# Tail of the routed-expert block loop: gate-first projections, a two-engine evacuation of the closing block, and filler matmuls

A Trainium2 kernel in raw Bass, reviewed for correctness before it was run.

## The reference

~~~python
import numpy as np
import jax
import jax.numpy as jnp
def _softmax(x, axis=-1):
    return jax.nn.softmax(x, axis=axis)
def _gelu(x):
    return jax.nn.gelu(x, approximate=True)
def _silu(x):
    return jax.nn.silu(x)
def _sigmoid(x):
    return jax.nn.sigmoid(x)
def _layernorm(x, axis=-1, eps=1e-05):
    m = jnp.mean(x, axis=axis, keepdims=True)
    v = jnp.var(x, axis=axis, keepdims=True)
    return (x - m) / jnp.sqrt(v + eps)
def _scatter_add(tgt, idx, src, axis=0):
    return tgt.at[idx].add(src)
def _segment_sum(src, seg, n):
    return jax.ops.segment_sum(src, seg, n)
kernel_name = 'mk_xattn_ffn_d1_seqx_r4_2a9f97'
def setup_inputs(seed: int=0):
    np.random.seed(seed)
    _w = jnp.asarray
    def _rec_inputs():
        import jax
        import jax.numpy as jnp
        _rk = jax.random.key(seed)
        x = 0.5 + 0.2887 * jax.random.normal(jax.random.fold_in(_rk, 1), (4, 512, 512), jnp.float32)
        _lenS = 512 - jax.random.randint(jax.random.fold_in(_rk, 7), (4,), 0, max(1, 512 // 4) + 1, jnp.int32)
        _lenS2 = 512 - jax.random.randint(jax.random.fold_in(_rk, 8), (4,), 0, max(1, 512 // 4) + 1, jnp.int32)
        _ctx_512P = jax.random.normal(jax.random.fold_in(_rk, 11), (4, 16, 128), jnp.float32)
        _ctx_512c = jax.random.dirichlet(jax.random.fold_in(_rk, 511), 0.3 * jnp.ones((16,), jnp.float32), (4, 512))
        _ctx_512t = jnp.einsum('bsk,bkd->bsd', _ctx_512c, _ctx_512P)
        _ctx_512t = _ctx_512t * jax.lax.rsqrt(jnp.mean(jnp.square(_ctx_512t)) + 1e-12) * 0.953939
        ctx_512 = -0.000392918 + 0.999932 * (_ctx_512t + 0.3 * jax.random.normal(jax.random.fold_in(_rk, 611), (4, 512, 128), jnp.float32))
        return (x, ctx_512)
    x, ctx_512 = _rec_inputs()
    def _L0_xattn_setup():
        import jax, jax.numpy as jnp
        import numpy as np
        B, N, D = (16, 512, 128)
        H = 4
        TOP_K_RATIO = 0.3
        key = jax.random.key(seed)
        k1, k2, k3, k4 = jax.random.split(key, 4)
        h = jax.random.normal(k1, (B, N, D), dtype=jnp.float32)
        adj_raw = jax.random.uniform(k2, (B, N, N), dtype=jnp.float32)
        lim = 1.0 / np.sqrt(D)
        Wq = jax.random.uniform(k3, (D, D), minval=-lim, maxval=lim, dtype=jnp.float32)
        Wk = jax.random.uniform(k4, (D, D), minval=-lim, maxval=lim, dtype=jnp.float32)
        gamma_raw = jnp.float32(-0.85)
        return {'h': h, 'adj_raw': adj_raw, 'Wq': Wq, 'Wk': Wk, 'gamma_raw': gamma_raw}
    _L0_xattn_all = _L0_xattn_setup()
    _L0_xattn_in = {k: v for k, v in _L0_xattn_all.items() if k in ('Wq', 'Wk', 'gamma_raw')}
    del _L0_xattn_all
    def _L0_ffn_setup():
        import jax, jax.numpy as jnp
        import numpy as np
        B, S, H, I, E, TOP_K, NS = (2, 512, 512, 352, 8, 2, 2)
        SI = I * NS
        INIT = 0.02
        key = jax.random.key(seed)
        ks = jax.random.split(key, 9)
        f32 = jnp.float32
        return {'hidden_states': jax.random.normal(ks[0], (B, S, H), f32), 'router_w': jax.random.normal(ks[1], (E, H), f32) * INIT, 'gate_w': jax.random.normal(ks[2], (E, H, I), f32) * INIT, 'up_w': jax.random.normal(ks[3], (E, H, I), f32) * INIT, 'down_w': jax.random.normal(ks[4], (E, I, H), f32) * INIT, 's_gate_w': jax.random.normal(ks[5], (H, SI), f32) * INIT, 's_gate_b': jnp.zeros((SI,), f32), 's_up_w': jax.random.normal(ks[6], (H, SI), f32) * INIT, 's_up_b': jnp.zeros((SI,), f32), 's_down_w': jax.random.normal(ks[7], (SI, H), f32) * INIT, 's_down_b': jnp.zeros((H,), f32)}
    _L0_ffn_all = _L0_ffn_setup()
    _L0_ffn_in = {k: v for k, v in _L0_ffn_all.items() if k in ('router_w', 'gate_w', 'up_w', 'down_w', 's_gate_w', 's_gate_b', 's_up_w', 's_up_b', 's_down_w', 's_down_b')}
    del _L0_ffn_all
    return {'x': x, 'ctx_512': ctx_512, 'L0_xattn_Wq': _L0_xattn_in['Wq'], 'L0_xattn_Wk': _L0_xattn_in['Wk'], 'L0_xattn_gamma_raw': _L0_xattn_in['gamma_raw'], 'L0_ffn_router_w': _L0_ffn_in['router_w'], 'L0_ffn_gate_w': _L0_ffn_in['gate_w'], 'L0_ffn_up_w': _L0_ffn_in['up_w'], 'L0_ffn_down_w': _L0_ffn_in['down_w'], 'L0_ffn_s_gate_w': _L0_ffn_in['s_gate_w'], 'L0_ffn_s_gate_b': _L0_ffn_in['s_gate_b'], 'L0_ffn_s_up_w': _L0_ffn_in['s_up_w'], 'L0_ffn_s_up_b': _L0_ffn_in['s_up_b'], 'L0_ffn_s_down_w': _L0_ffn_in['s_down_w'], 'L0_ffn_s_down_b': _L0_ffn_in['s_down_b']}
def reference(x, ctx_512, L0_xattn_Wq, L0_xattn_Wk, L0_xattn_gamma_raw, L0_ffn_router_w, L0_ffn_gate_w, L0_ffn_up_w, L0_ffn_down_w, L0_ffn_s_gate_w, L0_ffn_s_gate_b, L0_ffn_s_up_w, L0_ffn_s_up_b, L0_ffn_s_down_w, L0_ffn_s_down_b):
    import jax
    import jax.numpy as jnp
    def _L0_xattn_ref(h, adj_raw, Wq, Wk, gamma_raw):
        import jax, jax.numpy as jnp
        import numpy as np
        B, N, D = (16, 512, 128)
        H = 4
        TOP_K_RATIO = 0.3
        b, n, dm = h.shape
        d = dm // H
        Q = (h @ Wq.T).reshape(b, n, H, d).transpose(0, 2, 1, 3)
        K = (h @ Wk.T).reshape(b, n, H, d).transpose(0, 2, 1, 3)
        sim = jnp.einsum('bhnd,bhmd->bnm', Q, K) / (jnp.sqrt(jnp.float32(d)) * H)
        k = max(1, int(n * TOP_K_RATIO))
        topk_vals = jax.lax.top_k(sim, k)[0]
        threshold = topk_vals[:, :, -1:]
        sparse_mask = (sim >= threshold).astype(sim.dtype)
        A_learned = jax.nn.sigmoid(sim) * sparse_mask
        A_learned = (A_learned + jnp.swapaxes(A_learned, -1, -2)) * 0.5
        gamma = jax.nn.sigmoid(gamma_raw)
        return (1.0 - gamma) * adj_raw + gamma * A_learned
    def _L0_ffn_ref(hidden_states, router_w, gate_w, up_w, down_w, s_gate_w, s_gate_b, s_up_w, s_up_b, s_down_w, s_down_b):
        import jax, jax.numpy as jnp
        import numpy as np
        B, S, H, I, E, TOP_K, NS = (2, 512, 512, 352, 8, 2, 2)
        SI = I * NS
        INIT = 0.02
        b, s, h = hidden_states.shape
        x = hidden_states.reshape(-1, h)
        T = x.shape[0]
        num_experts = router_w.shape[0]
        logits = x @ router_w.T
        probs = jax.nn.softmax(logits.astype(jnp.float32), axis=-1)
        topk_w, topk_idx = jax.lax.top_k(probs, TOP_K)
        topk_w = topk_w / jnp.sum(topk_w, axis=-1, keepdims=True)
        combine = jnp.zeros((T, num_experts), probs.dtype)
        combine = combine.at[jnp.arange(T)[:, None], topk_idx].add(topk_w)
        def expert_step(acc, ws):
            gw, uw, dw, ce = ws
            out = jax.nn.silu(x @ gw) * (x @ uw) @ dw
            return (acc + ce[:, None].astype(out.dtype) * out, None)
        moe_out, _ = jax.lax.scan(expert_step, jnp.zeros_like(x), (gate_w, up_w, down_w, combine.T))
        shared = jax.nn.silu(x @ s_gate_w + s_gate_b) * (x @ s_up_w + s_up_b) @ s_down_w + s_down_b
        return (moe_out + shared).reshape(b, s, h)
    x = x + _L0_xattn_ref(ctx_512, _layernorm(x, axis=-1), L0_xattn_Wq, L0_xattn_Wk, L0_xattn_gamma_raw)
    x = x + _L0_ffn_ref(_layernorm(x, axis=-1), L0_ffn_router_w, L0_ffn_gate_w, L0_ffn_up_w, L0_ffn_down_w, L0_ffn_s_gate_w, L0_ffn_s_gate_b, L0_ffn_s_up_w, L0_ffn_s_up_b, L0_ffn_s_down_w, L0_ffn_s_down_b)
    return x
_drawn_inputs = setup_inputs
def setup_inputs(seed=0):
    import zlib
    import numpy as np
    out = dict(_drawn_inputs(seed))
    spreads = {'L0_ffn_s_gate_b': (0.0, 0.681),
     'L0_ffn_s_up_b': (0.0, 0.681),
     'L0_ffn_s_down_b': (0.0, 0.1)}
    factors = {}
    for name, (base, spread) in spreads.items():
        noise = np.random.default_rng([zlib.crc32(name.encode()), seed]).standard_normal(out[name].shape)
        drawn = base * np.exp(spread * noise) if base else spread * noise
        out[name] = jnp.asarray(drawn.astype(out[name].dtype))
    for name, factor in factors.items():
        out[name] = (out[name] * factor).astype(out[name].dtype)
    return out
~~~

## The kernel before

This version passed the check below.

Parts that the change does not touch are left out, as marked.

~~~python
from contextlib import ExitStack
import concourse.bass as bass
from concourse import mybir
F32 = mybir.dt.float32
F16 = mybir.dt.float16
I32 = mybir.dt.int32
U32 = mybir.dt.uint32
ALU = mybir.AluOpType
ACT = mybir.ActivationFunctionType
AX = mybir.AxisListType
P = 128
NB, S, D = 4, 512, 512
TB = S // P
NT = NB * TB
T = NB * S
C = 128
KD = D // P
E, TOPK = 8, 2
I = 352
SI = 704
HEADS = 4
EPS = 1e-5
KTH = int(S * 0.3)
WIN = 8
MIDDLE = KTH - WIN / 2 - 0.5
PROBES = 4
MAX_ACT_TILES = 3
START_Z = 0.52
SLOPE = 185.0
UNIT = 2.0 ** -10
WIDE = 9.0e-4
HALF_BITS = 0x1FBD1DF5
XS, WS, HS = 16.0, 64.0, 4.0
XW = XS * WS
HW = HS * WS
DOWN_ROWS = [0, 128, I - P]
DOWN_ZERO = [0, 0, 2 * P - (I - P)]
SH_ROWS = [0, 128, 256, 384, 512, SI - P]
SH_TAIL = SI - 5 * P
SH_ZERO = [0, 0, 0, 0, 0, P - SH_TAIL]
DC, SC = len(DOWN_ROWS), len(SH_ROWS)
GU = 2 * I
GU_HI, GU_LO = 0, KD * GU
DN_HI, DN_LO = 2 * KD * GU, 2 * KD * GU + DC * D
EW = DN_LO + DC * D
SH = (E - 2) * EW
SG_HI, SG_LO = SH, SH + KD * 2 * SI
SD_HI, SD_LO = SH + 2 * KD * 2 * SI, SH + 2 * KD * 2 * SI + SC * D
BLOCKS = T * TOPK // P + E - 1
SURE = 33
HEAD_BLOCKS = 21
GROUP = 8
TABLE_AT = {3: (0, 8), 4: (8, 16), 5: (16, 2 * NT)}
PLACES = 4
AT_BANK = [2, 3, 0, 1]
CONTEXT_AT, PROJ_AT = 2, 3
DUMMY = T
BCOLS = BLOCKS + BLOCKS % 2
ROW = 2 * D + 4
# ... lines 60 to 75 left out
UNITS = weight_units()
EARLY = 2 * KD
PER_EXPERT = KD + DC
RANKED = EARLY + SC
SECOND = RANKED + PER_EXPERT
LATE = RANKED + (E - 2) * PER_EXPERT
LAST = LATE + PER_EXPERT
# ... lines 83 to 86 left out
SUMMED = 2
X_STEPS = 2 * TB + 1
PE_LOWS = range(KD, 2 * KD)
LOW_PARTS = 2 * len(PE_LOWS)
def lows_done(n):
    return n - len(PE_LOWS)
FIRST_AT = [0, 2, 2, 2, 1, 1]
FIRST_LOW = [0, 0, 2, 2, 0, 2]
SECOND_AT = [2, 2, 0, 0]
BLOCK_AT = [2, 2, 2, 3, 3] + [2] * (HEAD_BLOCKS - 5)
AHEAD = sum(FIRST_AT) - PER_EXPERT
# ... lines 98 to 111 left out
STAGED = stage_counts()
def build(nc, x, ctx_in, wq, wk, gamma, router, gate, up, down, s_gate, s_gate_b, s_up, s_up_b, s_down, s_down_b,
          out, xn_dram):
    es = ExitStack()
    def sb(name, shape, dt=F32):
        return es.enter_context(nc.sbuf_tensor(name, shape, dt))
    def sem(name):
        return es.enter_context(nc.semaphore(name))
# ... lines 120 to 129 left out
    W = sb("W", [P, E * EW], F16)
# ... lines 131 to 248 left out
    bank = [es.enter_context(nc.psum_tensor(f"bank{i}", [P, 512], F32)) for i in range(8)]
# ... lines 250 to 260 left out
    d_xg = [sem(f"d_xg{i}") for i in range(2)]
    d_sc = [sem(f"d_sc{i}") for i in range(2)]
    s_const = sem("s_const")
    s_zero = sem("s_zero")
    s_chain = sem("s_chain")
    s_pool = sem("s_pool")
    s_fall = sem("s_fall")
    s_wT = sem("s_wT")
    s_wTc = sem("s_wTc")
    s_rw = sem("s_rw")
    s_gam = sem("s_gam")
    s_cT = sem("s_cT")
    s_cTc = sem("s_cTc")
    s_sim = sem("s_sim")
    s_simc = sem("s_simc")
    s_xsum = sem("s_xsum")
    s_sigA = sem("s_sigA")
    s_A = sem("s_A")
    s_AT = sem("s_AT")
    s_x1 = sem("s_x1")
    s_var = sem("s_var")
    s_aff = sem("s_aff")
    s_xa = sem("s_xa")
    s_rstd = sem("s_rstd")
    s_bad = sem("s_bad")
    s_badr = sem("s_badr")
    s_xn = sem("s_xn")
    s_xnT = sem("s_xnT")
    s_xT = sem("s_xT")
    s_lg = sem("s_lg")
    s_lgc = sem("s_lgc")
    s_gu = sem("s_gu")
    s_sg = sem("s_sg")
    s_t2 = sem("s_t2")
    s_hhi = sem("s_hhi")
    s_hlo = sem("s_hlo")
    s_yps = sem("s_yps")
    s_y = sem("s_y")
    s_ehi = sem("s_ehi")
    s_key = sem("s_key")
    s_order = sem("s_order")
    s_whi = sem("s_whi")
    s_wloD = sem("s_wloD")
    s_lowps = sem("s_lowps")
    s_wloA = sem("s_wloA")
    s_cnt = sem("s_cnt")
    s_probe = sem("s_probe")
# ... lines 308 to 318 left out
    s_x2ps = sem("s_x2ps")
    s_x2 = sem("s_x2")
    s_gu2 = sem("s_gu2")
    s_sig2 = sem("s_sig2")
    s_h2 = sem("s_h2")
# ... lines 324 to 339 left out
    N_CONST = 12
    @block.sync
    def _(sp):
# ... lines 343 to 345 left out
        def load(n):
            place, loaded = staged(n)
            at = 0
            if n == RANKED - 1:
                for half, (name, _, row, col, cols) in enumerate(UNITS[n][0]):
                    sp.dma_start(place[half * SH_TAIL:(half + 1) * SH_TAIL, 0:cols], dram[name][row:row + SH_TAIL, :]).then_inc(loaded, 16)
                return
            for name, _, row, col, cols in UNITS[n][0]:
# ... lines 354 to 416 left out
    def _(pool):
# ... lines 418 to 426 left out
        pool.tensor_scalar(minus16[:, :], ident[:, :], -1.0 / WS, None, ALU.mult)
        pool.tensor_copy(ident16[:, :], ident[:, :]).then_inc(s_const, 1)
        pool.iota(rank8[:, :], [[1, 8]], base=1, channel_multiplier=0, allow_small_or_imprecise_dtypes=True).then_inc(s_const, 1)
        pool.memset(pw[:, 1, :], -0.5)
        for b in range(2):
# ... lines 432 to 448 left out
        def routing_constants():
# ... lines 450 to 453 left out
            pool.wait_ge(s_A, NT)
            pool.iota(io8, [[1, E]], base=0, channel_multiplier=0, allow_small_or_imprecise_dtypes=True).then_inc(s_const, 1)
            pool.iota(k128, [[P, 16]], base=0, channel_multiplier=0, allow_small_or_imprecise_dtypes=True).then_inc(s_const, 1)
            pool.iota(iota, [[1, P]], base=0, channel_multiplier=0, allow_small_or_imprecise_dtypes=True).then_inc(s_const, 1)
            pool.iota(tokn.rearrange("p (g k) -> p g k", k=2), [[P, NT], [0, 2]], base=1, channel_multiplier=1, allow_small_or_imprecise_dtypes=True).then_inc(s_const, 1)
            pool.iota(dumf, [[0, 1]], base=DUMMY + 1, channel_multiplier=1, allow_small_or_imprecise_dtypes=True).then_inc(s_const, 1)
            pool.wait_ge(s_badr, NB)
            pool.wait_ge(s_const, N_CONST - 3)
            pool.tensor_copy(iota16, iota).then_inc(s_const, 1)
        for b in range(NB):
            power(2 * b)
            pool.wait_ge(s_bad, b + 1)
            pool.partition_all_reduce(bad[:, 1:2], bad[:, 0:1], P, bass.bass_isa.ReduceOp.max).then_inc(s_badr, 1)
            power(2 * b + 1)
            if b == NB - 1:
# ... lines 469 to 472 left out
        def gather(j, p):
            link2(pool.tensor_copy(gidx[:, p:p + 1], idx[:, bass.ds(j, 1)]), s_gi, j + 1)
            pool.indirect_dma_start(out=xrow[p][:, :], out_offset=None, in_=xn_dram,
                                    in_offset=bass.IndirectOffsetOnAxis(ap=gidx[:, p:p + 1], axis=0)).then_inc(d_xg[p], 16)
        def scatter(j, m, p):
            link2(pool.tensor_copy(sidx[:, p:p + 1], idx[:, bass.ds(j, 1)]), s_si, j + 1)
            if isinstance(j, int) and j == 0:
                for i in range(TB):
                    pool.wait_ge(d_y[i], 16 * NB)
            pool.wait_ge(s_y2, j + 1)
            if not (isinstance(j, int) and j == 0):
                pool.wait_ge(d_sc[1 - p], 16 * (m + 1) if p else 16 * m)
            pool.sem_inc(s_held, 1)
            pool.indirect_dma_start(out=out, out_offset=bass.IndirectOffsetOnAxis(ap=sidx[:, p:p + 1], axis=0),
                                    in_=y2[:, p, :], in_offset=None, compute_op=ALU.add).then_inc(d_sc[p], 16)
        def link2(ins, s, v):
            ins.then_inc(s, 1)
            pool.wait_ge(s, v)
            pool.sem_inc(s_held, 1)
        pool.wait_ge(s_route, 1)
        for i in range(TB):
            pool.wait_ge(d_xn[i], 16 * NB)
        pool.wait_ge(d_zero, 32)
        pool.wait_ge(d_wt, 16)
        gather(0, 0)
        gather(1, 1)
        for t in range(TB - 1):
            add_shared(NB - 1, t, ylasts[t])
        pool.wait_ge(s_x2, 1)
        gather(2, 0)
        def step(j, m, p, fetch=True, alone=False, ends=False):
            if fetch:
                pool.wait_ge(s_x2, j + 2)
                gather(j + 3, 1 - p)
            if isinstance(j, int) and j == 0:
                add_shared(NB - 1, TB - 1, ylasts[TB - 1])
            elif not alone:
                scatter(j - 1, m if p else m - 1, 1 - p)
        def close(j):
            scatter(j, j // 2, j % 2)
        def finish(j):
            for i in range(2):
                pool.wait_ge(d_sc[i], 16 * ((j + 2 - i) // 2))
                pool.wait_ge(d_xg[i], 16 * ((min(j + 3, BLOCKS - 1) + 2 - i) // 2))
        run_blocks(pool, used, step, close, finish)
    @block.scalar
    def _(act):
        loads = iter(range(EARLY, len(UNITS)))
        def split_hi(n):
            src, hi, lo, cols, zero = UNITS[n]
            if n == LATE:
                act.wait_ge(s_gu, NB * SC)
            if n == LAST:
                act.wait_ge(s_yps, NT)
            place, loaded = staged(n)
            act.wait_ge(loaded, STAGED[n])
            act.activation(W[:, hi:hi + cols], place, ACT.Copy, scale=WS).then_inc(s_whi, 1)
        def split_some(k):
            for _ in range(k):
                split_hi(next(loads))
        act.wait_ge(s_wT, 1)
        act.activation(wqk[:, :], bank[0][:, 0:C], ACT.Copy).then_inc(s_wTc, 1)
        def early_hi(n):
            src, hi, lo, cols, zero = UNITS[n]
            place, loaded = staged(n)
            act.wait_ge(loaded, STAGED[n])
            act.activation(W[:, hi:hi + cols], place, ACT.Copy, scale=WS).then_inc(s_ehi, 1)
        def round_low(f):
            act.wait_ge(s_lowps, f + 1)
            lo = UNITS[PE_LOWS[f // 2]][2] + (f % 2) * (SI // 2)
            act.activation(W[:, lo:lo + SI // 2], bank[4 + f % 4][:, 0:SI // 2], ACT.Copy, scale=WS).then_inc(s_wloA, 1)
        def small_inputs():
            act.wait_ge(s_wT, 2)
            act.activation(rwT[:, :, 0:E], bank[2][:, 0:KD * E].rearrange("p (c e) -> p c e", c=KD), ACT.Copy, scale=WS).then_inc(s_wTc, 1)
            act.wait_ge(d_in, 16 * (3 + 2 * SC))
            act.wait_ge(s_const, 5)
            act.activation(tail_lo[0:1, :], ysh[0:1, 1, :], ACT.Copy, scale=HW).then_inc(s_wTc, 1)
            act.activation(gam[:, 1:2], gam[:, 0:1], ACT.Sigmoid).then_inc(s_gam, 1)
        def context_T(b):
            act.wait_ge(s_cT, 2 * b + 1)
            act.activation(qT[:, :], bank[0][:, :], ACT.Copy).then_inc(s_cTc, 1)
        def proj(b):
            act.wait_ge(s_cT, 2 * b + 2)
            act.activation(kT[:, :], bank[1][:, :], ACT.Copy).then_inc(s_cTc, 1)
        def scores(b, t):
            g = TB * b + t
            act.wait_ge(s_sim, g + 1)
            if b:
                act.wait_ge(s_AT, TB * b)
                act.wait_ge(s_x1, TB * (b - 1) + t + 1)
            act.activation(sim[:, t, :], bank[t % 2][:, :], ACT.Copy, scale=UNIT).then_inc(s_simc, 1)
        def sig_scores(b, t):
            g = TB * b + t
            act.wait_ge(s_simc, g + 1)
            if b:
                act.wait_ge(s_A, g - TB + 1)
            act.activation(sigs[t], sim[:, t, :], ACT.Sigmoid, scale=1.0 / ((C / HEADS) ** 0.5 * HEADS * UNIT)).then_inc(s_sigA, 1)
        def sh_sig(b, q):
            n = SC * b + q
# ... lines 572 to 577 left out
            act.activation(sgt[dst, q % 2, :], bank[4 + 2 * (q % 2)][src, :], ACT.Silu, bias=bias[src, 0, q:q + 1],
                           scale=1.0 / XW).then_inc(s_sg, 1)
        def sh_hi(b, q):
            n = SC * b + q
# ... lines 582 to 585 left out
            if q == SC - 1:
                act.activation(hS[rows, 1, q, :], sgt[rows, q % 2, :], ACT.Copy, scale=HS / XW)
            act.activation(hS[rows, 0, q, :], sgt[rows, q % 2, :], ACT.Copy, scale=HS / XW).then_inc(s_hhi, 1)
        def normalise(b, t):
            if t == 0:
                act.wait_ge(s_nrm, b + 1)
                act.wait_ge(d_x1, 16 * TB * (b + 1))
            act.activation(xs[b % 2][:, t, :], xs[b % 2][:, t, :], ACT.Identity, bias=aff[:, 1, t:t + 1],
                           scale=rstd[:, t:t + 1]).then_inc(s_xn, 1)
        def x_hi(b, t):
            g = TB * b + t
# ... lines 597 to 599 left out
            act.activation(xT[:, 0, :, t * P:(t + 1) * P], xn_bank(b, t)[:, :].rearrange("p (c t) -> p c t", c=KD),
                           ACT.Copy).then_inc(s_xhi, 1)
        def count(b, it):
            act.wait_ge(s_probe, PROBES * b + it + 1)
# ... lines 604 to 606 left out
        def apply_ln(b):
            act.wait_ge(s_aff, b + 1)
            for t in range(TB):
                act.activation(xs[b % 2][:, t, :], xs[b % 2][:, t, :], ACT.Identity, bias=aff[:, 1, t:t + 1],
                               scale=aff[:, 0, t:t + 1]).then_inc(s_xa, 1)
        def shared_out(b, t, dst):
            g = TB * b + t
            act.wait_ge(s_yps, g + 1)
            if 0 < b < NB - 1:
                act.wait_ge(d_y[t], 16 * b)
            act.activation(dst, bank[4 + t][:, :], ACT.Copy, scale=1.0 / HW).then_inc(s_y, 1)
        def x_total(b, t):
            act.wait_ge(d_x[b], 16)
            if b and t == 0:
                act.wait_ge(s_aff, 1)
            if b or t > 1:
                act.wait_ge(s_xsum, X_STEPS * b + max(t - 1, 0))
            act.activation(sgt[:, t % 2, :], xs[b][:, t, :], ACT.Copy, accum_out=x_sum[:, 0, t:t + 1]).then_inc(s_xsum, 1)
        def x_mean(b):
            act.wait_ge(s_xsum, X_STEPS * b + TB)
            act.activation(x_sum[:, 1, :], x_sum[:, 0, :], ACT.Copy, scale=-1.0 / D).then_inc(s_xsum, 1)
        def x_square(b, t):
            act.wait_ge(s_xsum, X_STEPS * b + TB + max(t, 1))
            act.activation(sgt[:, t % 2, :], xs[b][:, t, :], ACT.Square, bias=x_sum[:, 1, t:t + 1],
                           accum_out=x_sum[:, 2, t:t + 1]).then_inc(s_xsum, 1)
# ... lines 632 to 742 left out
        for q in range(SC):
            sh_sig(NB - 1, q)
            if q == 0:
                act.wait_ge(s_top2, 1)
                act.activation(wt[:, 0, :], wt[:, 1, :], ACT.Sigmoid, scale=1.0 / XW).then_inc(s_wt, 1)
                act.wait_ge(s_wt, 1)
                act.activation(wt[:, 1, :], wt[:, 1, :], ACT.Sigmoid, scale=-1.0 / XW).then_inc(s_wt, 1)
                act.wait_ge(s_wt, 2)
                for i in range(TB):
                    act.wait_ge(d_xn[i], 16 * NB)
                act.dma_start(xn_dram[0:T, D:ROW // 2].rearrange("(g p) c -> p g c", p=P),
                              wtn.rearrange("p (g c) -> p g c", c=2)).then_inc(d_wt, 16)
            if q == SC - 1:
                split_some(FIRST_AT[q])
            sh_hi(NB - 1, q)
            if q < SC - 1:
                split_some(FIRST_AT[q])
        def routed_x(j, p):
            act.wait_ge(s_x2ps, j + 1)
            if not (isinstance(j, int) and j < 2):
                act.wait_ge(s_gu2, j - 1)
            act.activation(xT2[:, p, 0, :, :], bank[0][:, :].rearrange("p (c t) -> p c t", c=KD), ACT.Copy).then_inc(s_x2hi, 1)
        for t in range(TB):
            if t < TB - 1:
                shared_out(NB - 1, t, ylasts[t])
            if t == TB - 2:
                routed_x(0, 0)
            split_some(SECOND_AT[t])
        def routed_sig(j, p):
            act.wait_ge(s_gu2, j + 1)
            act.activation(sg2[:, p, :], bank[4 + 2 * p][:, 0:I], ACT.Silu, scale=1.0 / XW).then_inc(s_sig2, 1)
        def routed_h(j, p):
            act.wait_ge(s_h2ps, j + 1)
            if not (isinstance(j, int) and j < 2):
                act.wait_ge(s_y2ps, j - 1)
            act.activation(hT2[:, 0, :, p, :], bank[1][:, 0:DC * P].rearrange("p (c t) -> p c t", c=DC), ACT.Copy).then_inc(s_h2hi, 1)
        def routed_y(j, m, p):
            act.wait_ge(s_y2ps, j + 1)
            if isinstance(j, int) and j < 2:
                act.wait_ge(d_y[2 + p], 16 * NB)
            else:
                act.wait_ge(d_sc[p], 16 * m)
            act.activation(y2[:, p, :], bank[2 + p][:, :], ACT.Copy, scale=wcol[:, bass.ds(j, 1)]).then_inc(s_y2, 1)
        def step(j, m, p, fetch=True, alone=False, ends=False):
            first_block = isinstance(j, int) and j == 0
            if not first_block and not alone:
                routed_h(j - 1, 1 - p)
            if first_block or not (isinstance(j, int) and j == BLOCKS - 1):
                routed_x(j + 1, 1 - p)
            if isinstance(j, int) and 0 < j < HEAD_BLOCKS:
                split_some(BLOCK_AT[j])
            if ends:
                routed_y(j - 1, m if p else m - 1, 1 - p)
            routed_sig(j, p)
            if first_block:
                shared_out(NB - 1, TB - 1, ylasts[TB - 1])
                split_some(BLOCK_AT[j])
            elif not alone and not ends:
                routed_y(j - 1, m if p else m - 1, 1 - p)
        act.wait_ge(s_route, 1)
        def close(j):
            routed_h(j, j % 2)
            routed_y(j, j // 2, j % 2)
        def finish(j):
            pass
        run_blocks(act, used, step, close, finish)
    @block.tensor
    def _(pe):
        def keep_on(n, o=bank[7]):
            for _ in range(n):
                pe.matmul(o[:, :], zeros16[:, 0:P], zeros16[:, 0:512], start=True, stop=True)
        def form_low(f):
            n = PE_LOWS[f // 2]
            at = (f % 2) * (SI // 2)
            pe.wait_ge(s_ehi, n + 1)
            pe.wait_ge(s_const, 2)
            if f >= 4:
                pe.wait_ge(s_wloA, f - 3)
            o = bank[4 + f % 4][:, 0:SI // 2]
            hi = UNITS[n][1] + at
            pe.matmul(o, ident[:, :], staged(n)[0][:, at:at + SI // 2], start=True, stop=False)
            pe.matmul(o, minus16[:, :], W[:, hi:hi + SI // 2], start=False, stop=True).then_inc(s_lowps, 1)
        pe.wait_ge(s_zero, 1)
        keep_on(4)
        pe.wait_ge(s_const, 1)
        pe.wait_ge(d_w, 32)
        pe.matmul(bank[0][:, 0:C], below[:, 0:C], below[:, C:2 * C], start=True, stop=True).then_inc(s_wT, 1)
        def transpose_router():
            pe.wait_ge(d_in, 16 * (3 + 2 * SC))
            for c in range(KD):
                last = pe.transpose(bank[2][:, c * E:(c + 1) * E], ysh[0:E, 0, c * P:(c + 1) * P], ident[0:E, 0:E])
            last.then_inc(s_wT, 1)
# ... lines 835 to 845 left out
        def proj(b):
            pe.wait_ge(s_cTc, 2 * b + 1)
            pe.matmul(bank[1][:, :], wqk[:, :], qT[:, :], start=True, stop=True).then_inc(s_cT, 1)
        def scores(b, t):
            g = TB * b + t
# ... lines 851 to 855 left out
            else:
                pe.wait_ge(s_simc, g - 1)
            pe.matmul(bank[t % 2][:, :], kT[:, t * P:(t + 1) * P], qT[:, :], start=True, stop=True).then_inc(s_sim, 1)
        def transpose_A(b, t):
            g = TB * b + t
# ... lines 861 to 901 left out
        def shared_up(b, q):
            n = SC * b + q
            if n == 0:
                pe.wait_ge(s_wloD, KD)
                pe.wait_ge(s_wloA, LOW_PARTS)
            if q == 0:
# ... lines 908 to 981 left out
        for b in range(NB):
# ... lines 983 to 1008 left out
            if b == NB - 1:
                for t in range(TB - 1):
                    down_part(b - 1, t, range(SC - 2, SC), True)
            transpose_xn(b, 0)
            transpose_xn(b, 1)
            if 0 < b < NB - 1:
                for t in range(TB - 1):
                    down_part(b - 1, t, range(SC - 2, SC), True)
            elif b:
                down_part(b - 1, 3, range(0, 3))
# ... lines 1019 to 1022 left out
            elif b:
                down_part(b - 1, 3, range(3, SC), True)
            else:
                pe.wait_ge(s_wloA, LOW_PARTS)
                keep_on(4)
            logits(b)
        for q in range(SC):
            shared_up(NB - 1, q)
            if q == 0:
                rank()
            if q in TABLE_AT:
                table(*TABLE_AT[q])
        shared_down_pair(NB - 1)
        shared_down(NB - 1, 2)
        def routed_x(j, m, p):
            pe.wait_ge(d_xg[p], 16 * (m + 1))
            if isinstance(j, int) and j == 0:
                pe.wait_ge(s_route, 1)
            else:
                pe.wait_ge(s_x2, j)
            for c in range(KD):
                last = pe.transpose(bank[0][:, c * P:(c + 1) * P], xrow[p][:, c * P:(c + 1) * P], ident[:, :])
            last.then_inc(s_x2ps, 1)
        def routed_up(j, p, at, between=None):
            pe.wait_ge(s_x2, j + 1)
            if not (isinstance(j, int) and j < 2):
                pe.wait_ge(s_h2, j - 1)
            else:
                pe.wait_ge(s_y, NT - 2 + 2 * j)
            og, ou = bank[4 + 2 * p][:, 0:I], bank[5 + 2 * p][:, 0:I]
            for c in range(KD):
                if between and c == 1:
                    between()
                hi, lo = at + (GU_HI + c * GU), at + (GU_LO + c * GU)
                xh, xl = xT2[:, p, 0, c, :], xT2[:, p, 1, c, :]
                f, z = c == 0, c == KD - 1
                pe.matmul(og, xh, W[:, bass.ds(hi, I)], start=f, stop=False)
                pe.matmul(ou, xh, W[:, bass.ds(hi + I, I)], start=f, stop=False)
                pe.matmul(og, xh, W[:, bass.ds(lo, I)], start=False, stop=False)
                pe.matmul(ou, xh, W[:, bass.ds(lo + I, I)], start=False, stop=False)
                pe.matmul(og, xl, W[:, bass.ds(hi, I)], start=False, stop=z)
                last = pe.matmul(ou, xl, W[:, bass.ds(hi + I, I)], start=False, stop=z)
            last.then_inc(s_gu2, 1)
        def routed_hT(j, p):
            pe.wait_ge(s_h2, j + 1)
            if not (isinstance(j, int) and j == 0):
                pe.wait_ge(s_h2lo, j)
            for c in range(DC):
                last = pe.transpose(bank[1][:, c * P:(c + 1) * P], h2[:, p, DOWN_ROWS[c]:DOWN_ROWS[c] + P], ident[:, :])
            last.then_inc(s_h2ps, 1)
        def routed_down(j, p, at):
            pe.wait_ge(s_h2hi, j + 1)
            if not (isinstance(j, int) and j < 2):
                pe.wait_ge(s_y2, j - 1)
            o = bank[2 + p][:, :]
            for c in range(DC):
                hh = hT2[:, 0, c, p, :]
                wh, wl = W[:, bass.ds(at + (DN_HI + c * D), D)], W[:, bass.ds(at + (DN_LO + c * D), D)]
                pe.matmul(o, hh, wh, start=(c == 0), stop=False)
                pe.matmul(o, hh, wl, start=False, stop=False)
            pe.wait_ge(s_h2lo, j + 1)
            for c in range(DC):
                last = pe.matmul(o, hT2[:, 1, c, p, :], W[:, bass.ds(at + (DN_HI + c * D), D)], start=False, stop=(c == DC - 1))
            last.then_inc(s_y2ps, 1)
        def where(j):
            return pe.value_load(wbase[0:1, bass.ds(j, 1)], min_val=0, max_val=(E - 1) * EW)
        def step(j, m, p, fetch=True, alone=False, ends=False):
            first_block = isinstance(j, int) and j == 0
            if not first_block and not alone:
                routed_hT(j - 1, 1 - p)
            if first_block or not (isinstance(j, int) and j == BLOCKS - 1):
                routed_x(j + 1, m + (1 if p else 0), 1 - p)
            at = where(j)
            if not isinstance(j, int):
                pe.wait_ge(s_wloD, lows_done(len(UNITS)))
            elif j == 0:
                pe.wait_ge(s_wloD, lows_done(SECOND))
            elif j % 4 == 0 and j < HEAD_BLOCKS:
                pe.wait_ge(s_wloD, lows_done(SECOND + j // 4 * PER_EXPERT))
            if ends:
                routed_up(j, p, at, lambda: routed_down(j - 1, 1 - p, where(j - 1)))
                return
            routed_up(j, p, at)
            if first_block:
                down_part(NB - 1, TB - 1, range(3, SC), True)
            elif not alone:
                routed_down(j - 1, 1 - p, where(j - 1))
        routed_x(0, 0, 0)
        down_part(NB - 1, TB - 1, range(0, 3))
        def close(j):
            routed_hT(j, j % 2)
            routed_down(j, j % 2, where(j))
        def finish(j):
            pass
        run_blocks(pe, used, step, close, finish)
    @block.vector
    def _(dve):
        chain = [0]
        def link(ins):
            chain[0] += 1
            ins.then_inc(s_chain, 1)
            dve.wait_ge(s_chain, chain[0])
        dve.memset(ylast[:, :, :], 0.0).then_inc(s_zero, 1)
        def weight_lo(n):
            src, hi, lo, cols, zero = UNITS[n]
            if n < EARLY:
                dve.wait_ge(s_ehi, n + 1)
            else:
                dve.wait_ge(s_whi, n - EARLY + 1)
            rows = slice(P - SH_TAIL, P) if n == RANKED - 1 else slice(0, P)
            last = dve.scalar_tensor_tensor(W[rows, lo:lo + cols], staged(n)[0][rows], WS, W[rows, hi:hi + cols], ALU.mult, ALU.subtract)
            if zero and n >= RANKED:
                link(last)
                link(dve.memset(W[0:zero, hi:hi + cols], 0.0))
                last = dve.memset(W[0:zero, lo:lo + cols], 0.0)
            last.then_inc(s_wloD, 1)
        for n in range(KD - 1):
            weight_lo(n)
        dve.wait_ge(s_const, 4)
        def small_parts():
            dve.wait_ge(d_in, 16 * (3 + 2 * SC))
            dve.wait_ge(s_wTc, 3)
            dve.scalar_tensor_tensor(rwT[:, :, E:2 * E], bank[2][:, 0:KD * E].rearrange("p (c e) -> p c e", c=KD), WS,
                                     rwT[:, :, 0:E], ALU.mult, ALU.subtract)
            dve.scalar_tensor_tensor(tail_lo[32:33, :], ysh[0:1, 1, :], HW, tail_lo[0:1, :], ALU.mult, ALU.subtract).then_inc(s_rw, 1)
            dve.tensor_scalar(biasS[:, 1, :], bias[:, 1, :], XW, None, ALU.mult)
        def gamma_parts():
            dve.wait_ge(s_gam, 1)
# ... lines 1151 to 1159 left out
        def variance():
            for t in range(TB):
                last = dve.bn_aggr(mv[:, t, :], stats[:, t, :])
            link(last)
            dve.tensor_scalar(pw[:, 0, :], mv[:, :, 1], EPS, None, ALU.add).then_inc(s_var, 1)
        def score_stats(b, tiles):
            for t in tiles:
# ... lines 1167 to 1171 left out
        def threshold_start(b):
# ... lines 1173 to 1193 left out
            link(last)
            dve.tensor_scalar(nprobe[:, :], probe[:, 0, :], -1.0, None, ALU.mult).then_inc(s_probe, 1)
        def threshold_probe(b, it):
            if b > 1 and it == 0:
# ... lines 1198 to 1244 left out
        def threshold_end(b):
# ... lines 1246 to 1268 left out
            link(dve.tensor_scalar(msk[:, 1, :], hi_[:, 1, :], float(KTH - 1), None, ALU.is_gt))
            dve.tensor_reduce(bad[:, 0:1], msk[:, :, :].rearrange("p k t -> p (k t)"), AX.X, ALU.max).then_inc(s_bad, 1)
            for t in range(TB):
                last = dve.scalar_tensor_tensor(pick[:, t, :], rank8[:, :], dif[:, 0, t:t + 1], top[:, t, :], ALU.is_equal, ALU.mult)
# ... lines 1273 to 1281 left out
        def threshold_check(b):
# ... lines 1283 to 1294 left out
            with dve.If(missed > 0):
                for t in range(TB):
# ... lines 1297 to 1299 left out
                    with dve.Fori(0, rounds) as r:
                        dve.max(top[:, t, :], below[:, :]).then_inc(s_fall, 1)
                        dve.wait_ge(s_fall, 2 * r + (at + 2))
                        dve.sem_inc(s_held, 1)
                        dve.match_replace(below[:, :], top[:, t, :], below[:, :], -3e38).then_inc(s_fall, 1)
                        dve.wait_ge(s_fall, 2 * r + (at + 3))
                    dve.max(top[:, t, :], below[:, :]).then_inc(s_fall, 1)
                    dve.wait_ge(s_fall, at + per_tile - 1)
                    dve.tensor_copy(thr[:, t:t + 1], top[:, t, KTH - 8 * rounds - 1:KTH - 8 * rounds]).then_inc(s_fall, 1)
# ... lines 1309 to 1311 left out
        def layer_norm_x(b):
# ... lines 1313 to 1316 left out
            else:
                link(dve.tensor_tensor(aff[:, 1, :], x_sum[:, 1, :], aff[:, 0, :], ALU.mult))
            dve.tensor_scalar(aff[:, 0, :], aff[:, 0, :], 1.0, None, ALU.add).then_inc(s_aff, 1)
        def mask(b):
            for t in range(TB):
# ... lines 1322 to 1378 left out
        def shared_lo(b, q):
# ... lines 1380 to 1383 left out
            dve.scalar_tensor_tensor(low, sgt[rows, q % 2, :], HS / XW, hS[rows, 0, q, :], ALU.mult,
                                     ALU.subtract).then_inc(s_hlo, 1)
        def shared_hidden(b, q, last_lo=True, lo_first=True):
            n = SC * b + q
            if q and lo_first:
# ... lines 1389 to 1460 left out
        link(dve.tensor_tensor(blkc, iota[:, 0:BLOCKS].rearrange("p (j o) -> p j o", o=1).to_broadcast([P, BLOCKS, E]),
                               ends.rearrange("p (o e) -> p o e", o=1).to_broadcast([P, BLOCKS, E]), ALU.is_ge))
        link(dve.tensor_reduce(base_f, blkc, AX.X, ALU.add))
        dve.tensor_reduce(used_f, ends, AX.X, ALU.max)
        link(dve.tensor_scalar(base_f, base_f, float(E - 1), float(EW), ALU.min, ALU.mult))
        dve.tensor_copy(used_i[:, :], used_f)
# ... lines 1467 to 1476 left out
        for q in range(2, SC):
            if q == SC - 1:
                slots()
                later_weights(FIRST_LOW[q])
            shared_hidden(last_b, q, False)
            if q < SC - 1:
                one_hots(q - 1)
                later_weights(FIRST_LOW[q])
        later_weights(1)
        shared_lo(last_b, SC - 1)
        later_weights(AHEAD)
        def routed_x(j, p):
            weights = xrow[p][:, D:ROW // 2]
            dve.wait_ge(s_x2hi, j + 1)
            dve.tensor_tensor(second[:, p:p + 1], weights[:, 1:2], choice[:, 1, bass.ds(j, 1)], ALU.mult).then_inc(s_wsel, 1)
            dve.wait_ge(s_wsel, j + 1)
            dve.sem_inc(s_held, 1)
            dve.scalar_tensor_tensor(wcol[:, bass.ds(j, 1)], weights[:, 0:1], choice[:, 0, bass.ds(j, 1)], second[:, p:p + 1],
                                     ALU.mult, ALU.add)
            dve.tensor_tensor(xT2[:, p, 1, :, :], bank[0][:, :].rearrange("p (c t) -> p c t", c=KD), xT2[:, p, 0, :, :],
                              ALU.subtract).then_inc(s_x2, 1)
        def routed_hidden(j, p):
            dve.wait_ge(s_sig2, j + 1)
            if not (isinstance(j, int) and j < 2):
                dve.wait_ge(s_h2ps, j - 1)
            dve.scalar_tensor_tensor(h2[:, p, :], bank[5 + 2 * p][:, 0:I], HS / XW, sg2[:, p, :], ALU.mult,
                                     ALU.mult).then_inc(s_h2, 1)
        def routed_h(j, p):
            dve.wait_ge(s_h2hi, j + 1)
            dve.tensor_tensor(hT2[:, 1, :, p, :], bank[1][:, 0:DC * P].rearrange("p (c t) -> p c t", c=DC),
                              hT2[:, 0, :, p, :], ALU.subtract).then_inc(s_h2lo, 1)
        def step(j, m, p, fetch=True, alone=False, ends=False):
            first_block = isinstance(j, int) and j == 0
            if not first_block and not alone:
                routed_h(j - 1, 1 - p)
            if first_block or not (isinstance(j, int) and j == BLOCKS - 1):
                routed_x(j + 1, 1 - p)
            if isinstance(j, int) and 0 < j < HEAD_BLOCKS:
                later_weights(BLOCK_AT[j])
            routed_hidden(j, p)
            if first_block:
                later_weights(BLOCK_AT[j])
        routed_x(0, 0)
        later_weights(sum(SECOND_AT))
        def close(j):
            routed_h(j, j % 2)
        def finish(j):
            pass
        run_blocks(dve, used, step, close, finish)
    es.close()
def run_blocks(eng, used, step, close, finish):
    for j in range(HEAD_BLOCKS):
        step(j, j // 2, j % 2)
    with eng.Fori(0, (SURE - HEAD_BLOCKS) // 2) as i:
        step(2 * i + HEAD_BLOCKS, i + HEAD_BLOCKS // 2, 1)
        step(2 * i + (HEAD_BLOCKS + 1), i + (HEAD_BLOCKS // 2 + 1), 0)
    count = eng.value_load(used, min_val=0, max_val=BLOCKS)
    rest(eng, count, SURE, False, step, close, finish)
def rest(eng, used, j, closed, step, close, finish):
    if j == BLOCKS:
        finish(j - 1)
        return
    with eng.If(used > j):
        step(j, j // 2, j % 2, fetch=j + 3 < BLOCKS, alone=closed)
        step(j + 1, (j + 1) // 2, (j + 1) % 2, fetch=j + 4 < BLOCKS, ends=True)
        close(j + 1)
        rest(eng, used, j + 2, True, step, close, finish)
    with eng.Else():
        if not closed:
            close(j - 1)
        finish(j - 1)
def kernel(**inputs):
# ... lines 1549 to 1559 left out
    for name, shape in shapes.items():
        arrays[name + "_in"] = np.ascontiguousarray(inputs[name]).reshape(shape)
        args.append(nc.dram_tensor(name + "_in", shape, F32, kind="ExternalInput").ap())
    out = nc.dram_tensor("out_dram", (T + P, D), F32, kind="ExternalOutput").ap()
    xn_dram = nc.dram_tensor("xn_dram", (T + P, ROW // 2), F32, kind="Internal").ap()
# ... lines 1565 to 1568 left out
~~~

## The change

The change shortens the serial tail of the routed experts, where one block has no successor to hide behind. In an `ends` step the gate projection finishes first and signals `s_gate`, so ScalarE runs Silu while TensorE still forms the up projection. In `close`, ScalarE and VectorE each scale one half of the last output tile, with `s_yhalf` telling GpSimd that the second half is ready. Filler matmuls into an idle PSUM bank keep TensorE busy while it waits for the hidden activations.

~~~diff
--- before.py
+++ after.py
@@ -282,8 +282,10 @@
     s_aff = sem("s_aff")
     s_xa = sem("s_xa")
     s_rstd = sem("s_rstd")
     s_bad = sem("s_bad")
+    s_gate = sem("s_gate")
+    s_yhalf = sem("s_yhalf")
     s_badr = sem("s_badr")
     s_xn = sem("s_xn")
     s_xnT = sem("s_xnT")
     s_xT = sem("s_xT")
@@ -508,8 +510,9 @@
                 add_shared(NB - 1, TB - 1, ylasts[TB - 1])
             elif not alone:
                 scatter(j - 1, m if p else m - 1, 1 - p)
         def close(j):
+            pool.wait_ge(s_yhalf, closes(j))
             scatter(j, j // 2, j % 2)
         def finish(j):
             for i in range(2):
                 pool.wait_ge(d_sc[i], 16 * ((j + 2 - i) // 2))
@@ -767,10 +770,13 @@
                 shared_out(NB - 1, t, ylasts[t])
             if t == TB - 2:
                 routed_x(0, 0)
             split_some(SECOND_AT[t])
-        def routed_sig(j, p):
-            act.wait_ge(s_gu2, j + 1)
+        def routed_sig(j, p, ends=False):
+            if ends:
+                act.wait_ge(s_gate, closes(j))
+            else:
+                act.wait_ge(s_gu2, j + 1)
             act.activation(sg2[:, p, :], bank[4 + 2 * p][:, 0:I], ACT.Silu, scale=1.0 / XW).then_inc(s_sig2, 1)
         def routed_h(j, p):
             act.wait_ge(s_h2ps, j + 1)
             if not (isinstance(j, int) and j < 2):
@@ -792,18 +798,21 @@
             if isinstance(j, int) and 0 < j < HEAD_BLOCKS:
                 split_some(BLOCK_AT[j])
             if ends:
                 routed_y(j - 1, m if p else m - 1, 1 - p)
-            routed_sig(j, p)
+            routed_sig(j, p, ends)
             if first_block:
                 shared_out(NB - 1, TB - 1, ylasts[TB - 1])
                 split_some(BLOCK_AT[j])
             elif not alone and not ends:
                 routed_y(j - 1, m if p else m - 1, 1 - p)
         act.wait_ge(s_route, 1)
         def close(j):
-            routed_h(j, j % 2)
-            routed_y(j, j // 2, j % 2)
+            p = j % 2
+            routed_h(j, p)
+            act.wait_ge(s_y2ps, j + 1)
+            act.wait_ge(d_sc[p], 16 * (j // 2))
+            act.activation(y2[:, p, 0:D // 2], bank[2 + p][:, 0:D // 2], ACT.Copy, scale=wcol[:, j:j + 1]).then_inc(s_y2, 1)
         def finish(j):
             pass
         run_blocks(act, used, step, close, finish)
     @block.tensor
@@ -1042,8 +1051,21 @@
                 pe.wait_ge(s_x2, j)
             for c in range(KD):
                 last = pe.transpose(bank[0][:, c * P:(c + 1) * P], xrow[p][:, c * P:(c + 1) * P], ident[:, :])
             last.then_inc(s_x2ps, 1)
+        def routed_up_gate_first(j, p, at, between):
+            pe.wait_ge(s_x2, j + 1)
+            pe.wait_ge(s_h2, j - 1)
+            for o, half, gate in ((bank[4 + 2 * p][:, 0:I], 0, True), (bank[5 + 2 * p][:, 0:I], I, False)):
+                for c in range(KD):
+                    if gate and c == 2:
+                        between()
+                    hi, lo = at + (GU_HI + c * GU + half), at + (GU_LO + c * GU + half)
+                    xh, xl = xT2[:, p, 0, c, :], xT2[:, p, 1, c, :]
+                    pe.matmul(o, xh, W[:, bass.ds(hi, I)], start=(c == 0), stop=False)
+                    pe.matmul(o, xh, W[:, bass.ds(lo, I)], start=False, stop=False)
+                    last = pe.matmul(o, xl, W[:, bass.ds(hi, I)], start=False, stop=(c == KD - 1))
+                last.then_inc(s_gate if gate else s_gu2, 1)
         def routed_up(j, p, at, between=None):
             pe.wait_ge(s_x2, j + 1)
             if not (isinstance(j, int) and j < 2):
                 pe.wait_ge(s_h2, j - 1)
@@ -1099,20 +1121,26 @@
                 pe.wait_ge(s_wloD, lows_done(SECOND))
             elif j % 4 == 0 and j < HEAD_BLOCKS:
                 pe.wait_ge(s_wloD, lows_done(SECOND + j // 4 * PER_EXPERT))
             if ends:
-                routed_up(j, p, at, lambda: routed_down(j - 1, 1 - p, where(j - 1)))
+                routed_up_gate_first(j, p, at, lambda: routed_down(j - 1, 1 - p, where(j - 1)))
                 return
             routed_up(j, p, at)
             if first_block:
                 down_part(NB - 1, TB - 1, range(3, SC), True)
             elif not alone:
                 routed_down(j - 1, 1 - p, where(j - 1))
         routed_x(0, 0, 0)
         down_part(NB - 1, TB - 1, range(0, 3))
+        def keep_warm(n):
+            for _ in range(n):
+                pe.matmul(bank[7][:, :], ident16[:, :], W[:, GU_HI:GU_HI + D], start=True, stop=True)
         def close(j):
+            at = where(j)
+            keep_warm(2 if j >= SURE else 4)
             routed_hT(j, j % 2)
-            routed_down(j, j % 2, where(j))
+            keep_warm(2)
+            routed_down(j, j % 2, at)
         def finish(j):
             pass
         run_blocks(pe, used, step, close, finish)
     @block.vector
@@ -1494,10 +1522,12 @@
             dve.scalar_tensor_tensor(wcol[:, bass.ds(j, 1)], weights[:, 0:1], choice[:, 0, bass.ds(j, 1)], second[:, p:p + 1],
                                      ALU.mult, ALU.add)
             dve.tensor_tensor(xT2[:, p, 1, :, :], bank[0][:, :].rearrange("p (c t) -> p c t", c=KD), xT2[:, p, 0, :, :],
                               ALU.subtract).then_inc(s_x2, 1)
-        def routed_hidden(j, p):
+        def routed_hidden(j, p, ends=False):
             dve.wait_ge(s_sig2, j + 1)
+            if ends:
+                dve.wait_ge(s_gu2, j + 1)
             if not (isinstance(j, int) and j < 2):
                 dve.wait_ge(s_h2ps, j - 1)
             dve.scalar_tensor_tensor(h2[:, p, :], bank[5 + 2 * p][:, 0:I], HS / XW, sg2[:, p, :], ALU.mult,
                                      ALU.mult).then_inc(s_h2, 1)
@@ -1512,19 +1542,25 @@
             if first_block or not (isinstance(j, int) and j == BLOCKS - 1):
                 routed_x(j + 1, 1 - p)
             if isinstance(j, int) and 0 < j < HEAD_BLOCKS:
                 later_weights(BLOCK_AT[j])
-            routed_hidden(j, p)
+            routed_hidden(j, p, ends)
             if first_block:
                 later_weights(BLOCK_AT[j])
         routed_x(0, 0)
         later_weights(sum(SECOND_AT))
         def close(j):
-            routed_h(j, j % 2)
+            p = j % 2
+            routed_h(j, p)
+            dve.wait_ge(s_y2ps, j + 1)
+            dve.wait_ge(d_sc[p], 16 * (j // 2))
+            dve.tensor_scalar(y2[:, p, D // 2:D], bank[2 + p][:, D // 2:D], wcol[:, j:j + 1], None, ALU.mult).then_inc(s_yhalf, 1)
         def finish(j):
             pass
         run_blocks(dve, used, step, close, finish)
     es.close()
+def closes(j):
+    return max((j - SURE + 1) // 2, 1)
 def run_blocks(eng, used, step, close, finish):
     for j in range(HEAD_BLOCKS):
         step(j, j // 2, j % 2)
     with eng.Fori(0, (SURE - HEAD_BLOCKS) // 2) as i:
~~~

## The check

The check is the build for the chip, then a run in the instruction-level simulator with its race detector on. The run must end, and the outputs must be finite and agree with the reference within bounds. The ways it can end:

A. it passes
B. a data race: two accesses to the same memory (SBUF, PSUM or DRAM) that nothing orders, a PSUM bank conflict among them
C. a semaphore race: a wait that different increments can meet, or an increment or clear that is not ordered with a wait and can change what the wait sees
D. deadlock or hang: instructions wait on each other for ever, whether the build finds the cycle, the simulator stops, or the run times out
E. NaN or inf turns up in an output or on the way
F. wrong values: finite, but they differ from the reference by more than the check allows
G. a read of memory that was never written or still holds another tile's data, or an access out of bounds
H. the build refuses the kernel: no space, an operand or instruction that the hardware rules do not allow, or a check of the builder such as low-precision accumulation
I. the chip stops the program with an error

## The review, before the run

**Counts.** `BLOCKS` is 4096/128 + 7 = 39. The head and `Fori` cover blocks 0 to 32. `rest` then either closes 32, or runs pairs (33,34), (35,36), (37,38) and closes 34, 36, 38.
- `closes` gives 1 for 32, 1 for 34, 2 for 36 and 3 for 38. Closing 32 and closing 34 exclude each other.
- `s_yhalf` rises once per `close`, and `s_gate` once per `ends` step. Both match their waits on every path, and each has one producer.

**Gate first.**
- TensorE waits `s_h2 >= j - 1` before writing bank 4. That covers ScalarE's read for j-2, since `routed_hidden` waits on `s_sig2`. It also frees `sg2[:, p, :]`.
- `between()` runs at c == 2, before the gate's `stop`, and writes bank 3. Gate and up are in separate banks, each with its own `start`, so no accumulation is cleared.
- VectorE now waits `s_gu2 >= j + 1` itself before reading the up bank. `s_gu2` still rises last, so the `xT2` reuse waits keep their meaning.

**Filler in bank 7.**
- `close` always has even j, so the live up bank is 5. Bank 7's last reader is `routed_hidden(j-1)`.
- `routed_hT(j-1)` in the preceding `ends` step waits `s_h2 >= j`, so that read is over. For `close(32)`, step 32 in the loop waits the same way.
- The next `routed_up` in bank 7 opens with `start=True` on the same engine.
- `W[:, 0:512]` is in the high part of the expert ranked first, complete after `lows_done(len(UNITS))`. `ident16` precedes all this by far.

**Halved evacuation.**
- Both engines wait `s_y2ps >= j + 1` and `d_sc[0] >= 16 * (j // 2)`. For j = 34 that is 272: the 17 even scatters 0 to 32. Both halves of `y2[:, 0, :]` are therefore free.
- GpSimd waits on `s_yhalf` and, inside `scatter`, on `s_y2`, so neither half is sent early.
- `routed_down(36)` waits only `s_y2 >= 35`, which covers ScalarE's half of bank 2. VectorE's half is ordered through `routed_hT(36)`, which waits `s_h2 >= 37`. VectorE raises that after its `close(34)` read, in program order.
- VectorE reads `wcol[:, j:j+1]`, which it wrote in `routed_x(j)`. The wait on `s_y2ps` follows TensorE's wait on `s_x2`, raised after that write, so the same-engine dependency passes through semaphores.

**Least trusted place.** ScalarE reads `bank[2 + p][:, 0:D // 2]` while VectorE reads `bank[2 + p][:, D // 2:D]`, both released by the same `s_y2ps`. No bytes overlap and neither writes PSUM, so this is no ordinary data race. The Trainium skill's PSUM — Partial Sum Buffer page says that two engines reading one bank and quadrant at once do collide on the chip, disjoint columns included. If the detector counts read against read, this is reported as a bank conflict. Splitting by partition quadrant or ordering the two reads would remove the hazard.

**Second suspicion.** `s_gate = sem("s_gate")` rebinds the `s_gate` parameter of `build`, the shared gate weight. It is harmless if the `dram` table is built earlier. If the table is built after that line, `dram[name]` holds a semaphore and the build stops. That line is not shown.

**Numerics and operands.** In the gate and up projections only the order of some matmuls changes, not the order within a group. The VectorE scaling is a per-partition multiply from PSUM to SBUF. No deadlock appears: the filler waits on nothing, and each new wait has a producer that does not depend on anything the waiter issues after that wait.

Apart from the simultaneous bank 2 reads and the rebinding, each path closes. A detector keyed on conflicts involving a write would accept it.

Chances: A 0.50, B 0.31, C 0.02, D 0.03, E 0.01, F 0.02, G 0.01, H 0.09, I 0.01.

Forecast: A

## The result

The version failed with a data race.

~~~text
PsumBankConflict: PSUM bank conflict (core 0): DVE READ(bank2) and the earlier Activation READ(bank2) both use PSUM bank 2, partitions 0-31, and nothing orders them: the earlier instruction is Activation instruction #428 and engine DVE is only synchronized with Activation instructions through #427. Two engines may not access one 2048-byte PSUM bank within the same 32-partition quadrant at the same time, reads included and whether or not their bytes overlap (here partitions 0-127 on Activation and 0-127 on DVE): the bank is one single-ported RAM per partition and the hardware does not arbitrate. On trn2 the NEFF runs to completion and NRT reports TRAINIUM_NC_ERROR_TYPE_PSUM_COLLISION (NRT_EXEC_COMPLETED_WITH_ERR, code 1004), a colliding read can return corrupted data and a colliding Activation or DVE write is mostly dropped; measured for every pairing of a PE write, an Activation read or write and a DVE read or write in one block, clean across quadrants and across banks. Order the two with a semaphore wait, or put them on different banks. (neuron-cc's scheduler fences such pairs, in a pass concourse does not run; Tile serializes the accesses to each PSUM bank.)
Prior Instruction I-2205 : ACT Activation wait:S[d_sc0]>=272 out=[dt.float32@xb_set:[[2048, 128], [1, 256]]] in=[dt.float32@bank2_set:[[512, 128], [1, 256]], 0, dt.float32@wcol_set+34:[[39, 128], [1, 1]], 0] func=ActivationFunctionType.Copy  update:S[s_y2]++1
Current Instruction I-11576 : DVE TensorScalarPtr wait:S[d_sc0]>=272 out=[dt.float32@xb_set+256:[[2048, 128], [1, 256]]] in=[dt.float32@bank2_set+256:[[512, 128], [1, 256]], dt.float32@wcol_set+34:[[39, 128], [1, 1]]] op0=AluOpType.mult reverse0=False op1=AluOpType.bypass reverse1=False apply_transpose=False is_tensor_scalar_addr=False is_scalar_tensor_tensor=False is_tensor_tensor_scan=False negate_second_output=False  update:S[s_yhalf]++1
~~~

## The repair

A later version passed the same check. Against the failing version:

~~~diff
--- before.py
+++ after.py
@@ -278,19 +278,18 @@
     s_A = sem("s_A")
     s_AT = sem("s_AT")
     s_x1 = sem("s_x1")
     s_var = sem("s_var")
     s_aff = sem("s_aff")
     s_xa = sem("s_xa")
     s_rstd = sem("s_rstd")
     s_bad = sem("s_bad")
     s_gate = sem("s_gate")
-    s_yhalf = sem("s_yhalf")
     s_badr = sem("s_badr")
     s_xn = sem("s_xn")
     s_xnT = sem("s_xnT")
     s_xT = sem("s_xT")
     s_lg = sem("s_lg")
     s_lgc = sem("s_lgc")
     s_gu = sem("s_gu")
     s_sg = sem("s_sg")
     s_t2 = sem("s_t2")
@@ -505,19 +504,18 @@
         def step(j, m, p, fetch=True, alone=False, ends=False):
             if fetch:
                 pool.wait_ge(s_x2, j + 2)
                 gather(j + 3, 1 - p)
             if isinstance(j, int) and j == 0:
                 add_shared(NB - 1, TB - 1, ylasts[TB - 1])
             elif not alone:
                 scatter(j - 1, m if p else m - 1, 1 - p)
         def close(j):
-            pool.wait_ge(s_yhalf, closes(j))
             scatter(j, j // 2, j % 2)
         def finish(j):
             for i in range(2):
                 pool.wait_ge(d_sc[i], 16 * ((j + 2 - i) // 2))
                 pool.wait_ge(d_xg[i], 16 * ((min(j + 3, BLOCKS - 1) + 2 - i) // 2))
         run_blocks(pool, used, step, close, finish)
     @block.scalar
     def _(act):
         loads = iter(range(EARLY, len(UNITS)))
@@ -801,23 +799,20 @@
                 routed_y(j - 1, m if p else m - 1, 1 - p)
             routed_sig(j, p, ends)
             if first_block:
                 shared_out(NB - 1, TB - 1, ylasts[TB - 1])
                 split_some(BLOCK_AT[j])
             elif not alone and not ends:
                 routed_y(j - 1, m if p else m - 1, 1 - p)
         act.wait_ge(s_route, 1)
         def close(j):
-            p = j % 2
-            routed_h(j, p)
-            act.wait_ge(s_y2ps, j + 1)
-            act.wait_ge(d_sc[p], 16 * (j // 2))
-            act.activation(y2[:, p, 0:D // 2], bank[2 + p][:, 0:D // 2], ACT.Copy, scale=wcol[:, j:j + 1]).then_inc(s_y2, 1)
+            routed_h(j, j % 2)
+            routed_y(j, j // 2, j % 2)
         def finish(j):
             pass
         run_blocks(act, used, step, close, finish)
     @block.tensor
     def _(pe):
         def keep_on(n, o=bank[7]):
             for _ in range(n):
                 pe.matmul(o[:, :], zeros16[:, 0:P], zeros16[:, 0:512], start=True, stop=True)
         def form_low(f):
@@ -1543,23 +1538,19 @@
                 routed_x(j + 1, 1 - p)
             if isinstance(j, int) and 0 < j < HEAD_BLOCKS:
                 later_weights(BLOCK_AT[j])
             routed_hidden(j, p, ends)
             if first_block:
                 later_weights(BLOCK_AT[j])
         routed_x(0, 0)
         later_weights(sum(SECOND_AT))
         def close(j):
-            p = j % 2
-            routed_h(j, p)
-            dve.wait_ge(s_y2ps, j + 1)
-            dve.wait_ge(d_sc[p], 16 * (j // 2))
-            dve.tensor_scalar(y2[:, p, D // 2:D], bank[2 + p][:, D // 2:D], wcol[:, j:j + 1], None, ALU.mult).then_inc(s_yhalf, 1)
+            routed_h(j, j % 2)
         def finish(j):
             pass
         run_blocks(dve, used, step, close, finish)
     es.close()
 def closes(j):
     return max((j - SURE + 1) // 2, 1)
 def run_blocks(eng, used, step, close, finish):
     for j in range(HEAD_BLOCKS):
         step(j, j // 2, j % 2)
~~~

## Which parts matter

Each of these was run through the same check:

- only the part of the repair at lines 514 to 514 (from `pool.wait_ge(s_yhalf, closes(j))`) of the failing version: failed with a data race, as before
- only the part of the repair at lines 810 to 814 (from `p = j % 2`) of the failing version: failed with a data race, as before
- only the part of the repair at lines 1552 to 1556 (from `p = j % 2`) of the failing version: deadlocked ("DeadlockException: Deadlock detected! / simulate(): machine quiescent with 6 timeline(s) still parked — deadlock: /   core 0 I-11632: parked on SemWait { wait: SyncWait { sync_type: semaphore, id: 97, ant_name: Some("barrier_Pool_Activation_PE_DVE_SP_release"), wait_mode: sem_ge_imm, wait_value: Some(1), wait_reg: None }, receive_overhead_ns: 4 }")
- the repair without its part at lines 287 to 287 (from `s_yhalf = sem("s_yhalf")`) of the failing version: passed the check
- the repair without its part at lines 810 to 814 (from `p = j % 2`) of the failing version: passed the check

## Why

The fault is the split evacuation in `close`. ScalarE issues `act.activation(y2[:, p, 0:D // 2], bank[2 + p][:, 0:D // 2], ACT.Copy, scale=wcol[:, j:j + 1]).then_inc(s_y2, 1)`. VectorE issues `dve.tensor_scalar(y2[:, p, D // 2:D], bank[2 + p][:, D // 2:D], wcol[:, j:j + 1], None, ALU.mult).then_inc(s_yhalf, 1)`. The halves are disjoint in columns, but both lie in one 2048-byte bank and cover partitions 0-127.

The operands fix the trip. `wcol_set+34` is `wcol[:, j:j + 1]` with j = 34, so p = 0 and the bank is 2. The wait `S[d_sc0]>=272` is 16 * (34 // 2). This is `close(34)`, after the pair of blocks 33 and 34.

Before its half, each engine waits `s_y2ps >= 35` and `d_sc[0] >= 272`. Those waits order both reads after TensorE's writes and after the earlier scatters. Neither orders one read against the other.

ScalarE's read raises `s_y2`, on which VectorE does not wait. VectorE's read raises `s_yhalf`, on which only GpSimd waits. The message agrees: DVE is synchronized with Activation only through #427, while the read is #428. VectorE's `routed_h` waits on `s_h2hi`, raised by the ScalarE instruction just before that read, which fits.

The hunk at lines 1552 to 1556 removes the conflict, because VectorE no longer reads bank 2 in `close`. This cures the hazard: one engine is left reading the bank.

Line 514 must go with it. With 1552 to 1556 alone, GpSimd's `pool.wait_ge(s_yhalf, closes(j))` stands before its `scatter`, and the only increment of `s_yhalf` has been deleted from VectorE's `close`. No later instruction can meet the wait. The printed line shows only a timeline parked on a barrier, so naming the wait is a reading of the code. Line 514 alone leaves both reads and still raced.

Lines 810 to 814 alone also raced. They widen ScalarE's read and its write of `y2`, and VectorE still reads its half of the bank. The repair without them passed, so the check did not need them on this input.

By the code they are needed for the result. Without them, ScalarE fills columns 0 to 255 and nothing fills columns 256 to 511 of `y2[:, 0, :]`. Those columns still hold block 32's values, and `scatter` adds the whole row.

Why that passed is not settled. If `used` were 34, block 34 would hold only padding and its rows would presumably go to the dummy rows. Agreement within tolerance is another possibility. The value of `used` is not printed.

Line 287 is tidying: the repair passed without it. The gate-first projection, `s_gate`, the filler matmuls and `closes` stay in the repaired version and have nothing to do with the failure.

A different repair would keep the split and put `dve.wait_ge(s_y2, j + 1)` before VectorE's read. That would order the two reads but serialise them (not run).

## On a chip

Yes, if the two reads overlap in time, which is likely because the same `s_y2ps` releases both. The Trainium skill's PSUM — Partial Sum Buffer page reports ScalarE-read with VectorE-read on one bank and quadrant raising the collision error (status 1004) even at disjoint columns, with readers mostly getting wrong data. Those measurements used sixteen back-to-back accesses per engine, so how often this single pair would collide is not shown.

## The review in hindsight

The review named the cause and chose another letter. Under "Least trusted place" it quoted both reads of `bank[2 + p]`, saw that one `s_y2ps` releases both, and cited the rule that disjoint columns still collide.

The step that went wrong is the weight put on "A detector keyed on conflicts involving a write would accept it." That no bytes overlap and neither read writes PSUM was true, but outcome B lists PSUM bank conflicts by name. The review assumed, without support, that the detector might leave out read against read. The page it cited counts reads against reads among the collisions, so the rule already covered this pair.

The surrounding code pointed the same way. `routed_h` on VectorE reads bank 1 only after `dve.wait_ge(s_h2hi, j + 1)`, and `routed_x` reads bank 0 only after `dve.wait_ge(s_x2hi, j + 1)`. Silu and `routed_hidden` use different banks. The split in `close` is the one place in the changed code where two engines share a bank with no wait between them.

The second suspicion, the rebinding of `s_gate`, was empty: the repaired version keeps that line and passes. The counts for `s_gate` and `s_yhalf` were right.

## What to carry to other kernels

When work on a PSUM tile is split between ScalarE and VectorE, list the bank and the 32-partition quadrants each touches, reads included. Disjoint columns of one bank do not separate them; use different banks or quadrants, or a semaphore wait between the two engines. When a split is undone, remove the producer, the wait on its semaphore and the narrowed operand together: here removing the producer alone deadlocked. The version that kept the narrowed write passed the check, although by the code it scatters old data in half the columns, so a pass on one input does not prove a data-dependent tail.
